# A change to a kernel

A Trainium2 kernel in raw Bass. Each change is traced through the code before it is run; then its result is given, and at the end why.

## The inputs

From the reference program:

~~~python
kernel_name = 'mk_decoder_preln_d1_seqx_r8_14d6cb'
~~~

The reference program's inputs, by name, type and shape:

~~~text
x: float32 [8, 128, 256]
ctx_2048: float32 [8, 128, 256]
L0_attn_W_dq: float32 [256, 128]
L0_attn_W_uq: float32 [128, 224]
L0_attn_W_qr: float32 [128, 32]
L0_attn_W_dkv: float32 [256, 170]
L0_attn_W_ukv: float32 [170, 480]
L0_attn_W_kr: float32 [256, 32]
L0_attn_W_o: float32 [256, 256]
L0_attn_q_ln_w: float32 [128]
L0_attn_q_ln_b: float32 [128]
L0_attn_kv_ln_w: float32 [170]
L0_attn_kv_ln_b: float32 [170]
L0_xattn_Wh: float32 [2, 128, 128]
L0_xattn_wg_w: float32 [256, 256]
L0_xattn_wo_w: float32 [256, 256]
L0_xattn_gn_gamma: float32 [256]
L0_xattn_gn_beta: float32 [256]
L0_ffn_gate_w: float32 [16, 256]
L0_ffn_w_gate_up: float32 [16, 256, 352]
L0_ffn_w_down: float32 [16, 176, 256]
L0_ffn_shared_gate_up: float32 [256, 704]
L0_ffn_shared_down: float32 [352, 256]
~~~

## The kernel

This version passes the check below. Parts that the changes do not touch are left out, as marked.

~~~python
import math
import numpy as np
import concourse.bass as bass
from concourse import mybir
from contextlib import ExitStack
T = 128
B = 8
D = 256
KD = D // 128
H, DH = 16, 16
HN = 14
NOPE = HN * DH
# ... lines 13 to 23 left out
I = 176
# ... lines 25 to 28 left out
HT = T // 2
MORE = 2 * ((SLOTS - 1) // HT // 2 + 1)
BLOCKS = E + (MORE - E) // 2
HALVES = 2 * BLOCKS
THRESHOLDS = B * T // HT - 1
# ... lines 34 to 37 left out
RB = 4
SB = 4
PR = 4
PAIRS = B // 2
# ... lines 42 to 44 left out
R_THR, R_LOW, R_BLK, R_SLOT, R_TOK, R_DUMMY = (int(v) for v in np.cumsum([0, THRESHOLDS, E * E, HALVES, HT, 2 * B]))
R_RING, R_MORE, R_BASE, R_N = (int(v) for v in R_DUMMY + np.cumsum([BLOCKS, 2 * RB, MORE, E]))
# ... lines 47 to 66 left out
def routing_constants():
# ... lines 68 to 73 left out
    c[:, R_BLK:R_BLK + HALVES] = lower + upper
# ... lines 75 to 77 left out
    c[:, R_TOK:R_TOK + B] = T * np.arange(B)
    c[:, R_TOK + B:R_TOK + 2 * B] = p + 1
    c[:, R_RING:R_RING + RB] = E + 1 + 2 * (RB - 1 - np.arange(RB))
    c[:, R_RING + RB:R_RING + 2 * RB] = 2 * E + 2 * (RB - 1 - np.arange(RB))
# ... lines 82 to 88 left out
def decoder_layer(nc, x, x_t, ctx_in, table, table_b, table_r, w_m, w_q, w_kv, w_out, wh, wh_t, wg, wo, gn,
# ... lines 90 to 93 left out
    with ctx:
# ... lines 95 to 103 left out
        tabr = wm_s[:].rearrange("p k n -> p (k n)")[:, 0:R_N]
# ... lines 105 to 134 left out
        qx_s = sb("qx_s", [128, B, 4, T])
# ... lines 136 to 191 left out
        dve_block_hot, act_block_numbers, pool_block_numbers = sem("dve_block_hot"), sem("act_block_numbers"), sem("pool_block_numbers")
# ... lines 193 to 199 left out
        chain = sem("chain")
# ... lines 201 to 217 left out
        (dve_logits, act_router_exp, dve_top2, pe_counts, dve_block_experts) = [sem(n) for n in (
            "dve_logits act_router_exp dve_top2 pe_counts dve_block_experts").split()]
        dve_slot_hot, pe_slot_table, dve_rows, dma_ffn_in = [sem(n) for n in "dve_slot_hot pe_slot_table dve_rows dma_ffn_in".split()]
        act_shared_silu, dve_shared_hidden, pe_shared_down, dve_shared_added = [sem(n) for n in (
            "act_shared_silu dve_shared_hidden pe_shared_down dve_shared_added").split()]
        dma_gathered = [sem(f"dma_gathered{i}") for i in range(RB)]
        dma_scattered = [sem(f"dma_scattered{i}") for i in range(RB)]
# ... lines 225 to 255 left out
        ffn_bank = lambda q: bank[4 if q < PAIRS - 1 else 2]
# ... lines 257 to 274 left out
        ring_i = sb("ring_i", [1, RB], i32)
        bei = sb("bei", [1, MORE], i32)
        shared_bank = lambda q, c: bank[((6, 7, 1) if q < PAIRS - 1 else (5, 7, 6))[c]]
# ... lines 278 to 285 left out
        by = sb("by", [128, RB, D])
        qxr = [qx_s[:].rearrange("p b k t -> p (b k t)"), 0]
        hot = carve(qxr, B * HT).bitcast(bf16).rearrange("p (n t) -> p n t", n=2 * B)
        num = carve(qxr, 2 * B * HALVES).rearrange("p (n b) -> p n b", n=2 * B)
        num_b = carve(qxr, 2 * B * HALVES).bitcast(bf16).rearrange("p (f n b) -> p f n b", f=2, n=2 * B)
        bx = carve(qxr, RB * D).rearrange("p (r n) -> p r n", r=RB)
# ... lines 292 to 303 left out
        def _(sp):
# ... lines 305 to 333 left out
            sp.dma_start(tabr, table_r).then_inc(ld_table_r, 16)
# ... lines 335 to 341 left out
            for q in range(PAIRS):
# ... lines 343 to 345 left out
            sp.wait_ge(dve_block_experts, 1)
# ... lines 347 to 352 left out
                sp.dma_start(dn_x[:, j % SB], w_dn[bass.ds(e, 1), :, :, :].rearrange("e p k n -> p (e k) n")).then_inc(dma_staged[j % SB], 16)
            sp.wait_ge(dve_ring, 1)
            written = [sp.value_load(ring_i[0:1, r:r + 1], min_val=16, max_val=16 * len(range(r, BLOCKS, RB))) for r in range(RB)]
            for r in range(RB):
                sp.wait_ge(dma_scattered[r], written[r])
            for t in range(B):
                sp.dma_start(yg[t],
                             expert_out[0:SLOTS, :].rearrange("(k b p) d -> b p k d", k=2, b=B)[t]).then_inc(dma_token_outputs[t], 16)
            for t in range(B - 2):
                sp.wait_ge(dve_second_sum, t + 1)
                sp.dma_start(out[t, :, :], x_s[:, t, :]).then_inc(dma_out, 16)
            sp.wait_ge(dve_shared_added, PAIRS)
            sp.dma_start(out[B - 2, :, :], x_s[:, B - 2, :]).then_inc(dma_out, 16)
            for r in range(RB):
                sp.wait_ge(dma_scattered[r], 16 * len(range(r, BLOCKS, RB)))
            sp.wait_ge(dma_out, 16 * B)
        @block.gpsimd
        def _(pool):
            nc.gpsimd.memset(halfpow[:], -0.5).then_inc(set_pool, 1)
            nc.gpsimd.memset(v_s[:], 0.0).then_inc(set_pool, 1)
            pool.wait_ge(set_pool, 2)
            def rsqrt(kind, b, ready, done):
                pool.wait_ge(ready, b + 1)
                nc.gpsimd.tensor_tensor(rs[:, kind, b % 2, :], ve[:, kind, b % 2, :], halfpow[:, 0:1],
                                        ALU.pow).then_inc(done, 1)
            def rsqrt_latent(b):
                pool.wait_ge(dve_latents_var, b + 1)
                nc.gpsimd.tensor_tensor(rs2[:, b % 2, :], ve2[:, b % 2, :], halfpow[:, 0:2], ALU.pow).then_inc(pool_latents_rstd, 1)
            def rsqrt_x(n, lo, hi):
                pool.wait_ge(dve_x_var, n)
                nc.gpsimd.tensor_tensor(rsx[:, lo:hi], vex[:, lo:hi], halfpow[:, lo:hi], ALU.pow).then_inc(pool_x_rstd, 1)
            def spread_rden(b):
                pool.wait_ge(dve_rden, b + 1)
                if b == 0:
                    pool.wait_ge(pe_ctx_keys, 2 * XH)
                if b >= 1:
                    pool.wait_ge(pe_rden_T, b)
                nc.gpsimd.tensor_copy(rdx.rearrange("p (h d) -> p h d", h=H),
                                      rden[:, b % 2, :].unsqueeze(2).to_broadcast([128, H, DH])).then_inc(pool_rden_spread, 1)
            tiles = lambda b: 0 <= b < B
            rsqrt_x(1, 0, 1)
            rsqrt_latent(0)
            rsqrt_x(2, 1, 2)
            rsqrt_latent(1)
            rsqrt_x(3, 2, 4)
            for i in range(B):
                if tiles(i - 1):
                    spread_rden(i - 1)
                if tiles(i + 2):
                    rsqrt_latent(i + 2)
                if i == 0:
                    rsqrt_x(4, 4, B)
                if i == B - 1:
                    spread_rden(i)
                if tiles(i - 1):
                    rsqrt(LX1, i - 1, dve_x1_var, pool_x1_rstd)
            rsqrt(LX1, B - 1, dve_x1_var, pool_x1_rstd)
            def rsqrt_pair(kind, q, ready, done):
                pool.wait_ge(ready, q + 1)
                nc.gpsimd.tensor_tensor(rsp[:, kind, q % 2, :], vep[:, kind, q % 2, :], halfpow[:, 0:2], ALU.pow).then_inc(done, 1)
            def gate_mix(q):
                pool.wait_ge(dve_gates, q + 1) if q < PAIRS - 1 else pool.wait_ge(act_last_gates, 1)
                pool.wait_ge(act_mix_T, q + 1)
                if q >= 2:
                    pool.wait_ge(pe_cross_out, q - 1)
                nc.gpsimd.tensor_tensor(zT[q % 2][:], qx_s[:, 2 * q:2 * q + 2, 0:KD, :].rearrange("p b k t -> p k b t"),
                                        yT[q % 2][:], ALU.mult).then_inc(pool_gated, 1)
            rsqrt_pair(MIX, 0, dve_mix_var, pool_mix_rstd)
            rsqrt_pair(MIX, 1, dve_mix_var, pool_mix_rstd)
            gate_mix(0)
            rsqrt_pair(MIX, 2, dve_mix_var, pool_mix_rstd)
            rsqrt_pair(MIX, 3, dve_mix_var, pool_mix_rstd)
            gate_mix(1)
            gate_mix(2)
            rsqrt_pair(FFN, 0, dve_x2_var, pool_x2_rstd)
            gate_mix(3)
            rsqrt_pair(FFN, 1, dve_x2_var, pool_x2_rstd)
            rsqrt_pair(FFN, 2, dve_x2_var, pool_x2_rstd)
# ... lines 431 to 440 stand in the diff
            for i in range(BLOCKS + LAG):
                if i < BLOCKS:
                    if i >= RB:
                        pool.wait_ge(pe_block_T, i - RB + 1)
                    pool.indirect_dma_start(bx[:, i % RB, :], None, ffn_in[:],
                                            bass.IndirectOffsetOnAxis(ap=idx[:, 0, i:i + 1], axis=0)).then_inc(dma_gathered[i % RB], 16)
                k = i - LAG
                if k >= 0:
                    pool.wait_ge(act_expert_out, k + 1)
                    pool.indirect_dma_start(expert_out[:], bass.IndirectOffsetOnAxis(ap=idx[:, 1, k:k + 1], axis=0),
                                            by[:, k % RB, :], None).then_inc(dma_scattered[k % RB], 16)
        @block.tensor
        def _(pe):
            mm, tr = nc.tensor.matmul, nc.tensor.transpose
            def front_project(b):
                pe.wait_ge(ld_x_t[0 if b < 2 else 1], 16)
                if b >= 2:
                    pe.wait_ge(dve_queries, b)
                for k in range(KD):
                    if b == 0:
                        pe.wait_ge(dve_centred, k + 1)
                    last = mm(latent_bank(b)[:, 0:MW], xTr[:, k, b, :], wm_s[:, k, :], start=k == 0, stop=k == KD - 1)
                last.then_inc(pe_latents, 1)
            def weight_mean():
                pe.wait_ge(set_mean, 1)
                pe.wait_ge(ld_w_m, 16)
                for k in range(KD):
                    last = mm(bank[2][:, 0:MW], mean_w[:], wm_s[:, k, :], start=k == 0, stop=k == KD - 1)
                last.then_inc(pe_w_mean, 1)
            def latent_transpose(b):
                pe.wait_ge(dve_latents_normed, b + 1)
                tr(latent_bank(b)[:, 0:T], lat[:, b % 2, 0:QP], idf)
                for k in range(2):
                    last = tr(latent_bank(b)[0:KPH, (k + 1) * T:(k + 2) * T],
                              lat[:, b % 2, QP + k * KPH:QP + (k + 1) * KPH], idf)
                last.then_inc(pe_latents_T, 1)
            def keys_values(b):
                if b == 1:
                    pe.wait_ge(act_keys_values, 1)
                if b >= 2:
                    pe.wait_ge(act_probs_T, NC * (b - 1) - 1)
                for k in range(2):
                    last = mm(bank[3][:, 0:NOPE + D], ckvT[:, b % 2, k, :], wkv_s[:, k, :], start=k == 0, stop=k == 1)
                last.then_inc(pe_keys_values, 1)
            def queries(b):
                pe.wait_ge(act_latents, b + 1)
                mm(latent_bank(b)[:, 0:QW], cqT[:, b % 2, :], wq_s[:], start=True, stop=True).then_inc(pe_queries, 1)
            def qk_transpose(b):
                pe.wait_ge(dve_queries, b + 1)
                pe.wait_ge(act_keys_values, b + 1)
                for k in range(4):
                    last = tr(qk_bank(b)[:, k * T:(k + 1) * T], qk[:, b % 2, k * 128:(k + 1) * 128], idf)
                last.then_inc(pe_qk_T, 1)
            def masks(b):
                if b:
                    pe.wait_ge(act_exp, NC * b)
                for r in range(NC):
                    rows = slice(32 * r, 32 * r + 32)
                    for j in range(4):
                        mm(score_bank(r)[32 * j:32 * j + 32, :].rearrange("p (h k) -> p h k", h=CH), idb[rows, rows],
                           maskq[rows, j:j + 1, :].to_broadcast([32, CH, T]), start=True, stop=False, skip_group_check=True)
            def scores(b):
                pe.wait_ge(dve_qk_T, b + 1)
                for g in range(2):
                    for r in range(NC):
                        rows = slice(32 * r, 32 * r + 32)
                        last = mm(score_bank(r)[:, g * 2 * T:(g + 1) * 2 * T].rearrange("p (h k) -> p h k", h=2),
                                  qkT[rows, b % 2, g, :], kbd[rows, b % 2, g, :, :], start=False, stop=g == 1,
                                  skip_group_check=True)
                last.then_inc(pe_scores, 1)
            def prob_transpose(n):
                i, c = n // NC, n % NC
                pe.wait_ge(act_exp, n + 1)
                if c == 2:
                    pe.wait_ge(dve_qk_T, i + 2) if i < B - 1 else pe.wait_ge(act_x1_T, B - 2)
                elif 0 < n < NC * B - 1:
                    pe.wait_ge(act_probs_T, n - 1 if c == 3 else n)
# ... lines 518 to 659 left out
                    gates(2, 1)
                    cross_scores(0)
                if tiles(i + 2):
                    latent_transpose(i + 2)
                if i == 0:
                    ctx_keys(1, 1)
                prob_transpose(n + 2)
                if tiles(i - 2) and i < B - 1:
                    cross_transpose(i - 2)
            cross_scores(1)
            prob_transpose(NC * B - 1)
            cross_scores(2)
            weigh_values(NC * B - 4)
            weigh_values(NC * B - 3)
            weigh_values(NC * B - 2)
            rden_transpose(B - 1)
            weigh_values(NC * B - 1)
            cross_scores(3)
            out_project(B - 1)
            cross_transpose(B - 2)
            ctx_values(0, 0)
            cross_scores(4)
            cross_scores(5)
            ctx_values(0, 1)
            cross_scores(6)
            cross_transpose(B - 1)
            ctx_values(1, 0)
            cross_scores(7)
            ctx_values(1, 1)
            gates(3, 0)
            def cross_mix(q):
                pe.wait_ge(dve_decayed, 1)
                pe.wait_ge(act_ctx_values, q + 1)
                o = bank[mix_bank[q]][:].rearrange("p (b h e) -> p b h e", b=2, h=XH)
                for h in range(XH):
                    last = mm(o[:, :, h, :], aT[:, h, :], cv_s[:, 2 * q:2 * q + 2, h, :],
                              start=h == 0, stop=h == XH - 1, skip_group_check=True)
                last.then_inc(pe_mix, 1)
            def mix_transpose(q):
                pe.wait_ge(dve_mix_normed, q + 1)
                if q:
                    pe.wait_ge(act_mix_T, q)
                for b in range(2):
                    for k in range(KD):
                        last = tr(bank[2][:, (2 * k + b) * T:(2 * k + b + 1) * T],
                                  yh[q % 2][:, b, k * 128:(k + 1) * 128], idf)
                last.then_inc(pe_mix_T, 1)
            def cross_out(q):
                pe.wait_ge(pool_gated, q + 1)
                if q >= 2:
                    pe.wait_ge(dve_x2, q - 1)
                for b in range(2):
                    for k in range(KD):
                        last = mm(bank[cross_bank[q % 2]][:, b * D:(b + 1) * D], zT[q % 2][:, k, b, :], wo_s[:, k, :],
                                  start=b == 0 and k == 0, stop=b == 1 and k == KD - 1, skip_group_check=True)
                last.then_inc(pe_cross_out, 1)
            def ffn_transpose(q):
                pe.wait_ge(dve_ffn_in, q + 1)
                if q == PAIRS - 1:
                    pe.wait_ge(act_mix_T, PAIRS)
                elif q:
                    pe.wait_ge(act_ffn_in_T, q)
                for b in range(2):
                    for k in range(KD):
                        last = tr(ffn_bank(q)[:, (2 * k + b) * T:(2 * k + b + 1) * T],
                                  x1_s[:, 2 * q + b, k * 128:(k + 1) * 128], idf)
                last.then_inc(pe_ffn_in_T, 1)
            def routers():
                pe.wait_ge(act_ffn_in_T, PAIRS)
                for k in range(KD):
                    for q in range(PAIRS):
                        last = mm(bank[5][32 * q:32 * (q + 1), 0:2 * T].rearrange("p (b t) -> p b t", b=2), gate_s[:, k, :],
                                  xfT[:, k, q::PAIRS, :],
                                  start=k == 0, stop=k == KD - 1, skip_group_check=True)
                last.then_inc(pe_logits_T, 1)
            def logits_transpose():
                pe.wait_ge(act_logits_T, 1)
# ... lines 737 to 743 stand in the diff
                    pe.wait_ge(dve_logits, 1)
                elif q:
                    pe.wait_ge(dve_shared_hidden, n - SC + 1)
                for j in halves:
                    for k in range(KD):
# ... lines 749 to 754 stand in the diff
                pe.wait_ge(dve_shared_hidden, SC * (q + 1))
                if q >= 2:
                    pe.wait_ge(dve_shared_added, q - 1)
                for b in range(2):
                    for c in range(SC):
                        r = shared_rows(c)
                        last = mm(bank[shared_out(q)][:, b * D:(b + 1) * D], shT[0:r, q % 2, c, b * T:(b + 1) * T],
                                  sdn_s[0:r, c, :], start=c == 0, stop=c == SC - 1)
                last.then_inc(pe_shared_down, 1)
            def count_pairs():
                pe.wait_ge(dve_top2, 1)
                pe.wait_ge(set_ones, 1)
                rank = bank[2][:, 0:B * E]
                for t in range(B - 1):
                    mm(rank[:, (t + 1) * E:].rearrange("p (t e) -> p t e", e=E), onesb[:],
                       mb[:, t:t + 1, :].to_broadcast([128, B - 1 - t, E]), start=t == 0, stop=False,
                       skip_group_check=True)
                mm(rank, trib, mb[:].rearrange("p t e -> p (t e)"), start=False, stop=True, skip_group_check=True)
                for t in range(B):
# ... lines 774 to 780 stand in the diff
                    for t in range(B):
                        for f in range(2):
                            for u in range(2):
                                last = mm(bank[4][u * HT:(u + 1) * HT, k * BLOCKS:(k + 1) * BLOCKS], hot[:, k * B + t, :],
                                          num_b[:, f, k * B + t, u * BLOCKS:(u + 1) * BLOCKS],
                                          start=t == 0 and f == 0, stop=t == B - 1 and f == 1, skip_group_check=True)
                last.then_inc(pe_slot_table, 1)
            def block_transpose(i):
                slot = i % RB
                pe.wait_ge(dma_gathered[slot], 16 * (i // RB) + 16)
                if i >= 2:
                    pe.wait_ge(dve_block_T, i - 1)
                for k in range(KD):
                    last = tr(bank[6 + i % 2][:, k * T:(k + 1) * T], bx[:, slot, k * 128:(k + 1) * 128], idf)
                last.then_inc(pe_block_T, 1)
            def hidden_transpose(i):
                pe.wait_ge(dve_hidden, i + 1)
                if i >= 2:
                    pe.wait_ge(act_hidden_T, i - 1)
                if i == 1:
                    pe.wait_ge(dve_shared_added, PAIRS - 1)
                for k in range(2):
                    last = tr(hidden_bank(i)[0:IH, k * T:(k + 1) * T], bh[:, i % 2, k * IH:(k + 1) * IH], idf)
                last.then_inc(pe_hidden_T, 1)
            def expert_up(i):
                e = expert(i)
                pe.wait_ge(dve_block_T, i + 1)
                if i >= 2:
                    pe.wait_ge(dve_hidden, i - 1)
                if i >= E:
                    pe.wait_ge(dma_staged[(i - E) % SB], 32 * ((i - E) // SB + 1))
                for k in range(KD):
                    mm(bank[2 + i % 2][0:HT, 0:2 * I], bxT[:, i % 2, k, 0:HT], gu_s[:, k, bass.ds(e, 1), :],
                       start=k == 0, stop=k == KD - 1, skip_group_check=True)
                    last = mm(bank[2 + i % 2][HT:T, 0:2 * I], bxT[:, i % 2, k, HT:T],
                              gu_s[:, k, i, :] if i < E else gu_x[:, (i - E) % SB, k, :],
                              start=k == 0, stop=k == KD - 1, skip_group_check=True)
                last.then_inc(pe_expert_up, 1)
            def expert_down(i):
                e = expert(i)
                pe.wait_ge(act_hidden_T, i + 1)
                if i >= 2:
                    pe.wait_ge(act_expert_out, i - 1)
                if i == 1:
                    pe.wait_ge(dve_shared_hidden, SC * (PAIRS - 1) + 1)
                for k in range(2):
                    mm(bank[4 + i % 2][0:HT, 0:D], bhT[:, i % 2, k, 0:HT], dn_s[:, k, bass.ds(e, 1), :],
                       start=k == 0, stop=k == 1, skip_group_check=True)
                    last = mm(bank[4 + i % 2][HT:T, 0:D], bhT[:, i % 2, k, HT:T],
                              dn_s[:, k, i, :] if i < E else dn_x[:, (i - E) % SB, k, :],
                              start=k == 0, stop=k == 1, skip_group_check=True)
                last.then_inc(pe_expert_down, 1)
            expert_reg = [pe.alloc_register(f"expert{j}") for j in range(RB)]
            def read_expert(i):
                pe.reg_load(expert_reg[i % RB], bei[0:1, more_of(i):more_of(i) + 1])
            def expert(i):
                return pe.snap(expert_reg[i % RB], min_val=0, max_val=E - 1)
            pe.wait_ge(ld_gate, 16)
            for q in range(PAIRS):
                cross_mix(q)
            keep_busy(bank[5], 3)
            mix_transpose(0)
            keep_busy(bank[5], 4)
            mix_transpose(1)
            gates(3, 1)
            cross_out(0)
            mix_transpose(2)
            cross_out(1)
            mix_transpose(3)
            cross_out(2)
            pe.wait_ge(act_last_gates, 1)
            keep_busy(bank[5], 5)
            ffn_transpose(0)
            cross_out(3)
            ffn_transpose(1)
            pe.wait_ge(ld_shared, 48)
            shared_up(0, 0)
            shared_up(0, 1)
            ffn_transpose(2)
            ffn_transpose(3)
            shared_up(0, 2)
            routers()
            shared_up(1, 0, (0,))
            logits_transpose()
            shared_up(1, 0, (1,))
            shared_up(1, 1)
            shared_up(1, 2)
            count_pairs()
            shared_down(0)
            shared_up(2, 0)
            shared_up(2, 1)
            shared_up(2, 2)
# ... lines 873 to 885 stand in the diff
            expert_up(1)
            block_transpose(2)
            block_transpose(3)
            for i in range(2, BLOCKS):
                hidden_transpose(i - 2)
                expert_up(i)
                if i + 2 < BLOCKS:
                    block_transpose(i + 2)
                if i >= 3:
                    expert_down(i - 3)
                if i + 1 < BLOCKS:
                    read_expert(i + 1)
            hidden_transpose(BLOCKS - 2)
            expert_down(BLOCKS - 3)
            hidden_transpose(BLOCKS - 1)
            expert_down(BLOCKS - 2)
            expert_down(BLOCKS - 1)
            shared_up(PAIRS - 1, 1)
            shared_up(PAIRS - 1, 2)
            for c in range(SC):
                pe.wait_ge(dve_shared_hidden, SC * (PAIRS - 1) + c + 1)
                r = shared_rows(c)
                for b in range(2):
                    last = mm(last_pair_out(b), shT[0:r, (PAIRS - 1) % 2, c, b * T:(b + 1) * T], sdn_s[0:r, c, :],
                              start=c == 0, stop=c == SC - 1)
                    if c == SC - 1:
                        last.then_inc(pe_shared_down, 1)
        @block.scalar
        def _(act):
            copy = lambda o, i: nc.scalar.activation(o, i, ACT.Copy)
            def exps(n):
                act.wait_ge(dve_row_max, n + 1)
                if n >= 2:
                    act.wait_ge(pe_probs_T, n - 1)
                if n >= 2 * NC and n % NC == 0:
                    act.wait_ge(dve_rden, n // NC - 1)
                for h in range(CH):
                    d0 = n % NC // 2 * 8 + 2 * h + n % 2
                    last = nc.scalar.activation(pr_s[:, n % 2, h, :], score_bank(n)[:, h * T:(h + 1) * T], ACT.Exp,
                                                bias=mx[:, n % 4, h:h + 1], accum_out=den[:, n // NC % 2, d0:d0 + 1])
                last.then_inc(act_exp, 1)
            def kv_out(b):
                act.wait_ge(pe_keys_values, b + 1)
                if b >= 2:
                    act.wait_ge(pe_qk_T, b - 1)
                if b >= 3:
                    act.wait_ge(pe_weighed, NC * (b - 2))
                copy(qk[:, b % 2, D:D + NOPE], bank[3][:, 0:NOPE])
                copy(v_s[:, b % 3, :, 0:VB - DH].rearrange("p a (h e) -> p a h e", h=8)[:, :, :, 0:DH],
                     bank[3][:, NOPE:NOPE + D].rearrange("p (a h d) -> p a h d", a=2, h=8)).then_inc(act_keys_values, 1)
            def prT_out(n):
                act.wait_ge(pe_probs_T, n + 1)
                if n >= PR:
                    act.wait_ge(pe_weighed, n - PR + 1)
                copy(prT[:, n % PR, :, :].rearrange("p k t -> p (k t)"), probs_bank(n)[:]).then_inc(act_probs_T, 1)
            def x1T_out(b):
                act.wait_ge(pe_x1_T, b + 1)
                copy(qx_s[:, b, XH:XH + KD, :].rearrange("p k t -> p (k t)"),
                     x1T_out_bank(b)).then_inc(act_x1_T, 1)
            def last_gates_out():
                act.wait_ge(pe_gates, PAIRS)
                nc.scalar.activation(qx_s[:, B - 2:B, 0:KD, :], bank[4][:].rearrange("p (k b t) -> p b k t", k=KD, b=2),
                                     ACT.Relu).then_inc(act_last_gates, 1)
            def latents_out(b):
                act.wait_ge(pe_latents_T, b + 1)
                if b < 2:
                    nc.scalar.activation(cqT[:, b % 2, :], latent_bank(b)[:, 0:T], ACT.Identity, scale=lnq_s[:, 0:1], bias=lnq_s[:, 1:2])
                else:
                    act.wait_ge(dve_latents, b - 1)
                    act.wait_ge(pe_keys_values, b - 1)
                for k in range(2):
                    last = nc.scalar.activation(ckvT[:, b % 2, k, :], latent_bank(b)[0:KPH, (k + 1) * T:(k + 2) * T],
                                                ACT.Identity, scale=lnkv_s[:, k, 0:1], bias=lnkv_s[:, k, 1:2])
                last.then_inc(act_latents, 1)
            def wh_square_out():
                act.wait_ge(pe_wh_square, 1)
                copy(whm_s.rearrange("p h n -> p (h n)"), bank[7][:, 0:XH * HD]).then_inc(act_wh_square, 1)
# ... lines 963 to 1028 left out
            def block_numbers():
                act.wait_ge(dve_block_hot, 1)
                nc.scalar.activation(num_b[:, 1], num, ACT.Copy, scale=tabr[:, R_TOK + B:R_TOK + B + 1]).then_inc(act_block_numbers, 1)
# ... lines 1032 to 1065 left out
            def y_out(i):
                act.wait_ge(pe_expert_down, i + 1)
                if i >= RB:
                    act.wait_ge(dma_scattered[i % RB], 16 * (i // RB))
                copy(by[:, i % RB, :], bank[4 + i % 2][:, 0:D]).then_inc(act_expert_out, 1)
            shared_silu(PAIRS - 1, 0)
# ... lines 1072 to 1083 left out
            shared_silu(PAIRS - 1, 1)
            shared_silu(PAIRS - 1, 2)
            act.wait_ge(dve_shared_added, PAIRS + 1)
            act.dma_start(out[B - 1, :, :], x_s[:, B - 1, :]).then_inc(dma_out, 16)
        @block.vector
        def _(dve):
# ... lines 1090 to 1099 left out
            def normalize(kind, b, o, src):
                return V.tensor_scalar(o, src, ag[:, kind, b % 2, 0:1], rs[:, kind, b % 2, :], ALU.subtract, ALU.mult)
# ... lines 1102 to 1121 left out
            def qk_out(b):
# ... lines 1123 to 1126 left out
                for g in range(2):
                    last = V.tensor_tensor(kbd[:, b % 2, g, :, :],
                                           qk_bank(b)[:, (2 + g) * T:(3 + g) * T].unsqueeze(1).to_broadcast([128, 2, T]),
                                           tab[:, C_HEAD:C_HEAD + 2].unsqueeze(2).to_broadcast([128, 2, T]), ALU.mult)
                last.then_inc(dve_qk_T, 1)
            def rope(which, src, dst, done, scale=None):
# ... lines 1133 to 1135 left out
                src = src.unsqueeze(1).to_broadcast([128, 3, ROPE])
                if scale is None:
                    link(V.tensor_tensor(turns(t), src, cs, ALU.mult))
                else:
                    link(V.scalar_tensor_tensor(turns(t), src, scale, cs, ALU.mult, ALU.mult))
# ... lines 1141 to 1147 left out
            def latent_variance(b):
# ... lines 1149 to 1154 left out
                V.scalar_tensor_tensor(ve2[:, b % 2, :], vex[:, b:b + 1].to_broadcast([128, 2]), LN_EPS,
                                       ag2[:, b % 2, :, 1], ALU.mult, ALU.add).then_inc(dve_latents_var, 1)
            def latent_normalize(b):
# ... lines 1158 to 1161 left out
                for j, (lo, hi) in enumerate(((0, QP), (QP, QP + KP))):
                    V.tensor_scalar(lat[:, b % 2, lo:hi], latent_bank(b)[:, lo:hi], ag2[:, b % 2, j, 0:1],
                                    rs2[:, b % 2, j:j + 1], ALU.subtract, ALU.mult)
                dve.wait_ge(pool_x_rstd, min(b + 1, 3 + b // 4))
                rope(1, latent_bank(b)[:, QP + KP:MW], qk[:, b % 2, D + NOPE:2 * D], dve_latents_normed, rsx[:, b:b + 1])
            def query_latents_out(b):
                dve.wait_ge(pe_latents_T, b + 1)
                dve.wait_ge(pe_queries, b - 1)
                V.tensor_scalar(cqT[:, b % 2, :], latent_bank(b)[:, 0:T], lnq_s[:, 0:1], lnq_s[:, 1:2], ALU.mult,
# ... lines 1171 to 1187 left out
            def out_normalize(b):
# ... lines 1189 to 1192 left out
                V.tensor_tensor(oT[:, b % 2, :, :].rearrange("p k t -> p (k t)"), bank[6][:, 0:D], rdT, ALU.mult).then_inc(dve_attn_normed, 1)
# ... lines 1194 to 1262 left out
            link(V.tensor_tensor(atmp, bank[7][:, 0:XH * T].rearrange("p (h t) -> p h t", h=XH),
                                 tab[:, C_DECAY:C_DECAY + XH * T].rearrange("p (h t) -> p h t", h=XH), ALU.mult))
            link(V.scalar_tensor_tensor(aT, atmp, -1.0, atmp, ALU.mult, ALU.max))
# ... lines 1266 to 1272 left out
            def normalize_pair(kind, q, o, src):
                for b in range(2):
                    last = V.tensor_scalar(o[:, b, :], src[:, b, :], agp[:, kind, q % 2, b, 0:1],
                                           rsp[:, kind, q % 2, b:b + 1], ALU.subtract, ALU.mult)
# ... lines 1277 to 1299 left out
            def shared_mul(q, c):
                n, r = SC * q + c, shared_rows(c)
                dve.wait_ge(act_shared_silu, n + 1)
                if q >= 2:
                    dve.wait_ge(pe_shared_down, q - 1)
                V.tensor_tensor(shT[0:r, q % 2, c, :], shared_bank(q, c)[0:r, 2 * T:4 * T], sg[0:r, c, :],
                                ALU.mult).then_inc(dve_shared_hidden, 1)
            def shared_add(q):
                dve.wait_ge(pe_shared_down, q + 1)
                pair = x_s[:, 2 * q:2 * q + 2, :].rearrange("p b d -> p (b d)")
                V.tensor_tensor(pair, bank[shared_out(q)][:], pair, ALU.add).then_inc(dve_shared_added, 1)
            mix_variance(0)
            mix_variance(1)
            mix_normalize(0)
            mix_normalize(1)
            mix_variance(2)
            mix_variance(3)
            mix_normalize(2)
            mix_normalize(3)
            ffn_variance(0)
            ffn_variance(1)
            ffn_normalize(0)
            ffn_variance(2)
            ffn_normalize(1)
            ffn_variance(3)
            ffn_normalize(2)
            ffn_normalize(3)
            iota = tab[:, C_IOTA:C_IOTA + E].unsqueeze(1).to_broadcast([128, B, E])
            wide = lambda s: s.unsqueeze(2).to_broadcast([128, B, E])
            top_w, top_i = [s8[:, 0, :], s8[:, 1, :]], [s8[:, 2, :], s8[:, 3, :]]
            top_l = [s8[:, 4, :], s8[:, 5, :]]
            def index(k):
                link(V.scalar_tensor_tensor(t128[:, 1], t128[:, 0], float(E), iota, ALU.mult, ALU.add))
                link(V.tensor_reduce(top_i[k], t128[:, 1], op=ALU.min, axis=AX.X))
                link(V.tensor_tensor(oh[:, k], iota, wide(top_i[k]), ALU.is_equal))
            for c in range(SC):
                shared_mul(0, c)
            dve.wait_ge(pe_logits, 1)
            logits = bank[5][:, 2 * T:4 * T].rearrange("p (t e) -> p t e", t=B)[:, :, 0:E]
            link(V.reduce_max(top_l[0], logits, AX.X))
            link(V.tensor_tensor(t128[:, 0], logits, wide(top_l[0]), ALU.is_lt))
            index(0)
            link(V.scalar_tensor_tensor(rest, oh[:, 0], -3.0e38, logits, ALU.mult, ALU.add))
            link(V.reduce_max(top_l[1], rest, AX.X))
            link(V.tensor_tensor(t128[:, 0], rest, wide(top_l[1]), ALU.is_lt))
            index(1)
            V.tensor_tensor(mb[:], oh[:, 0], oh[:, 1], ALU.add).then_inc(dve_top2, 1)
            shared_mul(1, 0)
            shared_mul(1, 1)
            def router_weights():
                dve.wait_ge(act_router_exp, 1)
                link(V.reduce_sum(s8[:, 6, :], ex, AX.X))
                link(V.reciprocal(top_w[0], s8[:, 6, :]))
                link(V.tensor_tensor(top_w[1], second_exp, top_w[0], ALU.mult))
            dve.wait_ge(pe_counts, 1)
            dve.wait_ge(ld_table_r, 16)
            c = cmp[:, :, 0:THRESHOLDS]
            link(V.tensor_tensor(c, bank[2][:, B * E:(B + 1) * E].unsqueeze(2).to_broadcast([128, E, THRESHOLDS]),
                                 tabr[:, R_THR:R_THR + THRESHOLDS].unsqueeze(1).to_broadcast([128, E, THRESHOLDS]), ALU.is_gt))
            link(V.reduce_sum(nb[:, 0, :], c, AX.X))
            link(V.tensor_tensor(cmp, nb[:, 0, :].unsqueeze(1).to_broadcast([128, E, E]),
                                 tabr[:, R_LOW:R_LOW + E * E].rearrange("p (a b) -> p a b", a=E), ALU.mult))
            link(V.reduce_sum(nb[:, 1, :], cmp, AX.X))
            link(V.scalar_tensor_tensor(nb[:, 2, :], nb[:, 1, :], float(HT), tabr[:, R_BASE:R_BASE + E], ALU.mult, ALU.add))
            shared_mul(1, 2)
            rank = bank[2][:, 0:B * E].rearrange("p (t e) -> p t e", e=E)
            link(V.scalar_tensor_tensor(t128[:, 0], rank, float(HT), nb[:, 2, :].unsqueeze(1).to_broadcast([128, B, E]),
                                        ALU.is_ge, ALU.mult))
            link(V.tensor_tensor(t128[:, 1], rank, t128[:, 0], ALU.add))
            link(V.tensor_tensor(ohp, t128[:, 1:2].to_broadcast([128, 2, B, E]), oh, ALU.mult))
            link(V.reduce_sum(posf[:, 0, :], ohp.rearrange("p k t e -> p (k t) e"), AX.X))
            link(V.scalar_tensor_tensor(posf[:, 0, :], s8[:, 2:4, :].rearrange("p k t -> p (k t)"), float(HT), posf[:, 0, :],
                                        ALU.mult, ALU.add))
            link(V.tensor_copy(posi[:, 0, :], posf[:, 0, :]))
            V.tensor_single_scalar(posi[:, 1, :], posi[:, 0, :], HT - 1, op=ALU.bitwise_and)
            link(V.tensor_single_scalar(posi[:, 2, :], posi[:, 0, :], HT.bit_length() - 1, op=ALU.logical_shift_right))
            link(V.tensor_copy(posf[:, 1:3, :], posi[:, 1:3, :]))
            V.tensor_tensor(num, tabr[:, R_BLK:R_BLK + HALVES].unsqueeze(1).to_broadcast([128, 2 * B, HALVES]),
# ... lines 1378 to 1383 stand in the diff
            shared_mul(2, 1)
            dve.wait_ge(pe_slot_table, 1)
            best_n, second_n = bank[4][:, 0:BLOCKS], bank[4][:, BLOCKS:2 * BLOCKS]
            link(V.tensor_copy(ids[:, 0, :], second_n))
            link(V.tensor_tensor(ids[:, 1, :], best_n, ids[:, 0, :], ALU.add))
            link(V.tensor_scalar(ids[:, 2, :], ids[:, 0, :], 0.0, float(B * T), ALU.is_gt, ALU.mult))
            V.tensor_scalar(idx[:, 0, :], ids[:, 1, :], -1.0, 0.0, ALU.add, ALU.max)
            link(V.scalar_tensor_tensor(ids[:, 3, :], ids[:, 1, :], 0.0, tabr[:, R_DUMMY:R_DUMMY + BLOCKS],
                                        ALU.is_equal, ALU.mult))
            link(V.tensor_tensor(ids[:, 3, :], ids[:, 3, :], ids[:, 2, :], ALU.add))
            V.scalar_tensor_tensor(idx[:, 1, :], ids[:, 3, :], -1.0, ids[:, 1, :], ALU.add, ALU.add).then_inc(dve_rows, 1)
            shared_mul(2, 2)
            shared_add(0)
            link(V.tensor_tensor(bcmp, nb[0:1, 1, :].unsqueeze(1).to_broadcast([1, MORE, E]),
                                 tabr[0:1, R_MORE:R_MORE + MORE].unsqueeze(2).to_broadcast([1, MORE, E]), ALU.is_le))
            link(V.reduce_sum(be[:, 0, :], bcmp, AX.X))
            V.tensor_scalar_add(bei[:], be[:, 0, :], -1.0).then_inc(dve_block_experts, 1)
            link(V.tensor_scalar(be[:, 1, 0:RB], tabr[0:1, R_RING:R_RING + RB], nb[0:1, 0, E - 1:E], nb[0:1, 1, E - 1:E],
                                 ALU.add, ALU.add))
            link(V.tensor_tensor(be[:, 1, 0:RB], be[:, 1, 0:RB], tabr[0:1, R_RING + RB:R_RING + 2 * RB], ALU.max))
            link(V.tensor_copy(ring_i[:], be[:, 1, 0:RB]))
            link(V.tensor_single_scalar(ring_i[:], ring_i[:], RB.bit_length(), op=ALU.logical_shift_right))
            V.tensor_single_scalar(ring_i[:], ring_i[:], 4, op=ALU.logical_shift_left).then_inc(dve_ring, 1)
            def bT_out(i):
                dve.wait_ge(pe_block_T, i + 1)
                if i >= 2:
                    dve.wait_ge(pe_expert_up, i - 1)
                V.tensor_copy(bxT[:, i % 2, :, :].rearrange("p k t -> p (k t)"), bank[6 + i % 2][:, 0:D]).then_inc(dve_block_T, 1)
            def h_mul(i):
                dve.wait_ge(act_expert_silu, i + 1)
                if i >= 2:
                    dve.wait_ge(pe_hidden_T, i - 1)
                V.tensor_tensor(bh[:, i % 2, :], bank[2 + i % 2][:, I:2 * I], bs[:, i % 2, :], ALU.mult).then_inc(dve_hidden, 1)
            def weigh_pair(t):
                dve.wait_ge(dve_shared_added, min(t // 2 + 1, PAIRS - 1))
                for k in range(2):
                    for u in (t, t + 1):
                        dve.wait_ge(dve_first_sum, u + 1) if k else dve.wait_ge(dma_token_outputs[u], 16)
                        V.scalar_tensor_tensor(x_s[:, u, :], yg[u][:, k, :], top_w[k][:, u:u + 1], x_s[:, u, :],
                                               ALU.mult, ALU.add).then_inc(dve_second_sum if k else dve_first_sum, 1)
            bT_out(0)
            shared_add(1)
            bT_out(1)
            shared_mul(PAIRS - 1, 0)
            h_mul(0)
            shared_add(2)
            bT_out(2)
            h_mul(1)
            bT_out(3)
            router_weights()
            for i in range(2, BLOCKS):
                h_mul(i)
                if i + 2 < BLOCKS:
                    bT_out(i + 2)
            weigh_pair(0)
            weigh_pair(2)
            weigh_pair(4)
            shared_mul(PAIRS - 1, 1)
            weigh_pair(6)
            shared_mul(PAIRS - 1, 2)
            for b in range(2):
                t = B - 2 + b
                dve.wait_ge(pe_shared_down, PAIRS + b)
                dve.wait_ge(dve_second_sum, t + 1)
                V.tensor_tensor(x_s[:, t, :], last_pair_out(b), x_s[:, t, :], ALU.add).then_inc(dve_shared_added, 1)
def kernel(**inputs):
    import numpy as _np
    import concourse.bacc as _bacc
    from concourse import mybir as _mybir
    from concourse.bass_utils import run_bass_kernel_spmd as _run
    g = {k: _np.asarray(v) for k, v in inputs.items()}
    def by_quadrant(w):
        lead = w.shape[0]
        return w.reshape(lead, 2, 2, 2, 2, DH)
    def halves_first(w, lo=0):
        w = w.copy()
        w[:, lo:lo + ROPE] = w[:, lo:lo + ROPE].reshape(-1, 2, 2, DH // 2).transpose(0, 2, 1, 3).reshape(-1, ROPE)
        return w
# ... lines 1462 to 1498 left out
~~~

## The check

Each version is built for the chip and then run in the instruction-level simulator with its race detector on. The run must end, and the outputs must be finite and agree with the reference within bounds. A version can fail by a data race, a semaphore race, a deadlock, NaN or inf, wrong values, a read of memory that it has not written, or a refusal by the build. The simulator fills memory that was never written with NaN and refuses most reads of bytes that still belong to an earlier tile.

## Change 1, to the kernel above

~~~diff
--- before.py
+++ after.py
@@ -431,10 +431,8 @@
             rsqrt_pair(FFN, 3, dve_x2_var, pool_x2_rstd)
             pool.wait_ge(ld_table_r, 16)
             pool.wait_ge(dve_block_hot, 1)
-            for k in range(2):
-                last = nc.gpsimd.tensor_tensor(num_b[:, 0, k * B:(k + 1) * B, :], num[:, k * B:(k + 1) * B, :],
-                                               tabr[:, R_TOK:R_TOK + B].unsqueeze(2).to_broadcast([128, B, HALVES]), ALU.mult)
-            last.then_inc(pool_block_numbers, 1)
+            nc.gpsimd.tensor_tensor(num_b[:, 0, 0:B, :], num[:, 0:B, :],
+                                    tabr[:, R_TOK:R_TOK + B].unsqueeze(2).to_broadcast([128, B, HALVES]), ALU.mult).then_inc(pool_block_numbers, 1)
             LAG = RB + 4
             pool.wait_ge(dma_ffn_in, 16 * PAIRS)
             pool.wait_ge(dve_rows, 1)
@@ -737,7 +735,7 @@
                 for b in range(2):
                     last = tr(bank[5][:, (2 + b) * T:(3 + b) * T], lgT[:, b * T:(b + 1) * T], idf)
                 last.then_inc(pe_logits, 1)
-            def shared_up(q, c, halves=(0, 1)):
+            def shared_up(q, c, halves=(0, 1), between=()):
                 n, r = SC * q + c, shared_rows(c)
                 pe.wait_ge(act_ffn_in_T, q + 1)
                 if q == PAIRS - 1 and c == 0:
@@ -749,6 +747,8 @@
                         last = mm(shared_bank(q, c)[0:r, 2 * j * T:2 * (j + 1) * T],
                                   sgu_s[:, k, j * SI + c * 128:j * SI + c * 128 + r],
                                   xfT[:, k, 2 * q:2 * q + 2, :].rearrange("p b t -> p (b t)"), start=k == 0, stop=k == KD - 1)
+                        for i in between[KD * j + k:KD * j + k + 1]:
+                            read_expert(i)
                 if 1 in halves:
                     last.then_inc(pe_shared_up, 1)
             def shared_down(q):
@@ -774,7 +774,7 @@
                     last = mm(bank[2][:, B * E:(B + 1) * E], onesb[:], mb[:, t, :], start=t == 0, stop=t == B - 1)
                 last.then_inc(pe_counts, 1)
             def slot_table():
-                pe.wait_ge(dve_slot_hot, 1)
+                pe.wait_ge(dve_slot_hot, 2)
                 pe.wait_ge(pool_block_numbers, 1)
                 pe.wait_ge(act_block_numbers, 1)
                 for k in range(2):
@@ -873,13 +873,11 @@
             slot_table()
             shared_down(1)
             shared_down(2)
+            pe.wait_ge(dve_block_experts, 1)
+            shared_up(PAIRS - 1, 0, between=range(RB - 1))
             block_transpose(0)
-            pe.wait_ge(dve_block_experts, 1)
-            for i in range(RB - 1):
-                read_expert(i)
             pe.wait_ge(ld_gate_up, 16 * 8)
             pe.wait_ge(ld_down, 16 * 4)
-            shared_up(PAIRS - 1, 0)
             block_transpose(1)
             expert_up(0)
             pe.wait_ge(dve_shared_added, 2)
@@ -1378,6 +1376,8 @@
                                  posf[:, 2, :].unsqueeze(2).to_broadcast([128, 2 * B, HALVES]), ALU.is_equal).then_inc(dve_block_hot, 1)
             V.tensor_tensor(hot, tabr[:, R_SLOT:R_SLOT + HT].unsqueeze(1).to_broadcast([128, 2 * B, HT]),
                             posf[:, 1, :].unsqueeze(2).to_broadcast([128, 2 * B, HT]), ALU.is_equal).then_inc(dve_slot_hot, 1)
+            V.tensor_tensor(num_b[:, 0, B:2 * B, :], num[:, B:2 * B, :],
+                            tabr[:, R_TOK:R_TOK + B].unsqueeze(2).to_broadcast([128, B, HALVES]), ALU.mult).then_inc(dve_slot_hot, 1)
             link(V.tensor_tensor(second_gap, top_l[1], top_l[0], ALU.subtract))
             V.tensor_tensor(lg, logits, wide(top_l[0]), ALU.subtract).then_inc(dve_logits, 1)
             shared_mul(2, 0)
~~~

### Trace

1. The hunks in order.
 - Pool: the two-trip loop filling `num_b[:, 0]` becomes one instruction over rows `0:B`, still incrementing `pool_block_numbers` once.
 - `shared_up`: a `between` argument and a loop of `read_expert(i)` after each matmul.
 - `slot_table`: the wait on `dve_slot_hot` goes from 1 to 2.
 - PE order: `dve_block_experts` wait and `shared_up(PAIRS - 1, 0, between=range(RB - 1))` now precede `block_transpose(0)`. The separate read loop and the later `shared_up` call go.
 - DVE: after `hot`, a new multiply writes `num_b[:, 0, B:2 * B, :]` from `num[:, B:2 * B, :]` and `tabr`, and increments `dve_slot_hot`.

2. Pool half. B is 8, so rows 0..7 are written by Pool and rows 8..15 by DVE. Old trip k=0 covered 0:8 and trip k=1 covered 8:16, both with the same `R_TOK` columns, so the values match. `pool.wait_ge(dve_block_hot, 1)` and `pool.wait_ge(ld_table_r, 16)` still stand before the Pool instruction. Plane `num_b[:, 1]` belongs to ACT. The three writers touch disjoint bytes.

3. Does `slot_table` wait for all three writers? It reads `hot[:, k * B + t, :]` and both planes of `num_b`, all 16 rows. `dve_slot_hot` is incremented once by `hot` and once by the new multiply, both on the DVE queue, so value 2 implies both have completed. The Pool and ACT waits each stay at 1. Consumer side covered.

4. `between` with RB = 4: `range(3)`. KD is 2. At j=0,k=0 the slice `[0:1]` gives expert 0; at j=0,k=1, `[1:2]` gives 1; at j=1,k=0, `[2:3]` gives 2; at j=1,k=1, `[3:4]` is empty. Three reads, as before. For other callers `()` sliced is empty. `read_expert` is defined later in the same PE function but before any call of `shared_up`, so the name resolves. The loads of `bei` follow `pe.wait_ge(dve_block_experts, 1)`, and `bei` carries that increment. They are not matmuls, so the accumulation flags of the group in the bank are undisturbed.

5. Could the earlier `shared_up(3, 0)` deadlock or hit a bank still in use? It writes `bank[5]`. It waits on `dve_logits` (last printed DVE read of the logits, the `lg` instruction) because q is 3 and c is 0. DVE reaches `dve_block_experts` after `shared_mul(2, 2)` and `shared_add(0)`. These need `shared_up(2, *)`, `slot_table` and `shared_down(0)`, all issued earlier on PE. `shared_down(2)` waits for `dve_shared_hidden` 9 and `dve_shared_added` 1, both reachable before that. No cycle appears. `block_transpose(0)` uses bank 6, and nothing the moved call writes is in bank 6. The `ld_gate_up` and `ld_down` waits still precede `expert_up(0)`.

6. Operands of the new DVE multiply: `num` fp32 in SBUF, `tabr` broadcast in SBUF, output bf16 in SBUF, all from partition 0 over 128 partitions. Legal, and the two inputs start in the same quadrant. `tabr` is covered by `dve.wait_ge(ld_table_r, 16)`, earlier on this queue. The output bytes lie in `qx_s`, whose Pool readers `gate_mix` end in `pool_gated`; through `cross_out`, the feed-forward transposes and `pe_counts` the DVE is behind them.

7. Remaining input: who writes `num`, and does the new read wait for it? The writer is the DVE instruction `V.tensor_tensor(num, ..., ALU.is_equal).then_inc(dve_block_hot, 1)`. It is not wrapped in `link(...)`. Next comes `V.tensor_tensor(hot, ...).then_inc(dve_slot_hot, 1)`, also unlinked, which does not read `num`. Third is the new multiply, reading `num[:, B:2 * B, :]`. Printed lines on the DVE queue between writer and reader: no `wait_ge`. The last preceding link is on `posf[:, 1:3, :]`, issued before `num` was started, so its wait says nothing about `num`.

8. Is DVE queue order enough? The Trainium skill's VectorE page says the pipeline drain does not make a same-engine read-after-write safe, and that AWS's compiler wants a semaphore for such a pair. The page also reports that one intervening DVE instruction removed the stale reads in the measured cases, and `hot` is one such instruction. That is an observation of silicon, not an ordering edge such as a semaphore gives.

9. How does the kernel itself treat a producer with one unrelated instruction between? In `weigh_pair`, for t=0 the order is first sum 0, first sum 1, second sum 0; the third reads `x_s[:, 0, :]` written two instructions back, and it carries `dve.wait_ge(dve_first_sum, u + 1)`. The last loop similarly waits on `dve_second_sum` though `shared_mul` intervenes. Where an unlinked producer is later read, as with `posi[:, 1, :]`, a linked instruction follows it before the read: the link's wait on a later instruction covers the earlier one. Here `hot` is not linked, so no such cover exists. The definition of `link` is left out, but neither `num` nor `hot` goes through it.

10. Moving this read changed its protection. On Pool the same read stood behind `pool.wait_ge(dve_block_hot, 1)`; ACT's stands behind `act.wait_ge(dve_block_hot, 1)`. On DVE the counterpart is missing. `num` write and `num` read are thus unordered: a read-after-write in SBUF over rows 8..15.

11. Other places after it: `link(second_gap)` follows and touches neither `num` nor `num_b`. The `num_b` write itself is ordered to PE by step 3.

12. Weighing: PE reordering, register reads, bank 5 and the counts close. What stays open is the DVE reading `num` with no semaphore after its own write. It is met on every schedule at the new instruction, before any output value could differ. The forecast is a data race reported on `num`; the residue of doubt is whether the detector counts queue order across one intervening instruction as an ordering.

Verdict before the run: it fails with a data race (chance of passing: 14 in 100).

### Result

The version failed with a data race.

~~~text
RaceCondition: Single-core race (core 0)
READ(qx_s) without proper synchronization with prior op WRITE(qx_s) which is DVE instruction #345, but this READ is only synchronized with DVE instructions through #344.
Prior Instruction I-4406 : DVE TensorTensor wait:S[chain]>=106 out=[dt.float32@qx_s_set+512:[[4096, 128], [1, 768]]] in=[dt.float32@wm_s_set+271:[[660, 128], [0, 16], [1, 48]], dt.float32@posf_set+32:[[48, 128], [1, 16], [0, 48]]] op=AluOpType.is_equal  update:S[dve_block_hot]++1
Current Instruction I-4408 : DVE TensorTensor out=[dt.bfloat16@qx_s_set+2944:[[8192, 128], [1, 384]]] in=[dt.float32@qx_s_set+896:[[4096, 128], [1, 384]], dt.float32@wm_s_set+383:[[660, 128], [1, 8], [0, 48]]] op=AluOpType.mult  update:S[dve_slot_hot]++1
~~~

## Trying a fix

Steps 7 and 10 found this. I-4406, DVE #345, writes `num` at offset 512; I-4408 reads from 896, row 8, since 512 + 8 * 48 = 896. The read is synchronized only through #344. It lacks a DVE wait on `dve_block_hot`, placed after `hot`, which does not need it.

~~~diff
--- before.py
+++ after.py
@@ -1377,4 +1377,5 @@
             V.tensor_tensor(hot, tabr[:, R_SLOT:R_SLOT + HT].unsqueeze(1).to_broadcast([128, 2 * B, HT]),
                             posf[:, 1, :].unsqueeze(2).to_broadcast([128, 2 * B, HT]), ALU.is_equal).then_inc(dve_slot_hot, 1)
+            dve.wait_ge(dve_block_hot, 1)
             V.tensor_tensor(num_b[:, 0, B:2 * B, :], num[:, B:2 * B, :],
                             tabr[:, R_TOK:R_TOK + B].unsqueeze(2).to_broadcast([128, B, HALVES]), ALU.mult).then_inc(dve_slot_hot, 1)
~~~

The `num` write raises `dve_block_hot` to 1 on completion, so the multiply starts behind it. The increment precedes the wait in the same queue and needs nothing later, so no deadlock arises, and no count changes: `dve_slot_hot` still reaches 2. The remaining risk is a second fault hidden by the first, in the moved `shared_up` call or in left-out readers of the `qx_s` bytes; the printed waits speak against both. Chance of passing: 88 in 100.

The patched version passed the check.

The run confirms that waiting on the writer's own increment orders the read of `num`, and that no second fault shows in the simulator; the patched version was not run on a chip. The patch cures the fault and keeps every part of the change. It gives up only a start of the multiply before the `num` write completes, which the data forbids anyway. The moved `shared_up` was not tested alone.

## Why change 1 failed

The checker's message shows the rule that decides the case: on VectorE, queue order alone does not order a read after a write; a semaphore wait that covers the write does. The Trainium skill's VectorE page says that the pipeline drain does not make such a read safe either. Before the change, Pool did this read behind `pool.wait_ge(dve_block_hot, 1)`.

Chip harm is unclear (not run): the page measured stale reads between neighbouring instructions and found that one intervening instruction removed them, as `hot` may do here; that is a measurement, not an ordering.

The trace in hindsight. The forecast was right. Steps 7 and 10 decided it, and both hold. The counts hold: expert reads 0, 1 and 2, `dve_slot_hot` 2, and in `shared_down(2)` the waits 9 and 1. Step 9's account of `link` rests on its left-out definition. The result settles the doubt in step 12: one intervening instruction does not count as an order for the checker. The patched version keeps the moved `shared_up` and its register reads, so in the simulator they raised no fault.

To carry over. When work moves to the engine that produces its input, check that the move keeps a semaphore wait or an explicit drain that covers the producer's write: the wait on its own increment, or on that of a later compute instruction of the same queue. For the checker, VectorE queue order with an unrelated instruction between does not replace that wait.
